# A change to a kernel

A Trainium2 kernel in Tile for eight cores. Each change is traced through the code before it is run; then its result is given, and at the end why.

## The inputs

From the reference program:

~~~python
kernel_name = 'mk_seq_preln_d1_jaxref_r4_509993'
~~~

The reference program's inputs, by name, type and shape, before any split over the cores:

~~~text
L0_attn_x: bfloat16 [4, 1024, 256]
L0_attn_qkv_w: bfloat16 [768, 256]
L0_attn_qkv_b: bfloat16 [768]
L0_attn_proj_w: bfloat16 [256, 256]
L0_attn_proj_b: bfloat16 [256]
L0_ffn_centroids: bfloat16 [8, 256]
L0_ffn_ln_g: bfloat16 [8, 256]
L0_ffn_ln_b: bfloat16 [8, 256]
L0_ffn_w1: bfloat16 [8, 1024, 256]
L0_ffn_b1: bfloat16 [8, 1024]
L0_ffn_w2: bfloat16 [8, 256, 1024]
L0_ffn_b2: bfloat16 [8, 256]
~~~

## The kernel

This version passes the check below. Parts that the changes do not touch are left out, as marked.

~~~python
import contextlib
import numpy as np
import concourse.bass as bass
import concourse.tile as tile
from concourse import mybir
from concourse.kernels.custom_comms.mesh import tile_mesh_allgather_device
from concourse.libnrt import PhysicalAddress, get_dma_mask_from_physical, logical_to_physical_core_id
BF = mybir.dt.bfloat16
F32 = mybir.dt.float32
I16 = mybir.dt.int16
I32 = mybir.dt.int32
ACTF = mybir.ActivationFunctionType
OP = mybir.AluOpType
AX = mybir.AxisListType
P = 128
D = 256
H = 16
S = 1024
Q = 512
E = 8
F = 1024
C = 64
WCOLS = 4360
GROUPS = [list(range(8))]
EPS = 1e-5
SAFE = 4 * (70 / 72) ** 2
OVN = C + 0.5
SHARD = ("core_a", "core_b", "hbm")
def input_shard_spec():
    return {
        "L0_attn_x": (("core_a", "core_b"), None, None),
        "L0_ffn_w1": (SHARD, None, None),
        "L0_ffn_w2": (SHARD, None, None),
        "L0_ffn_b1": (SHARD, None),
        "L0_ffn_b2": (SHARD, None),
        "L0_ffn_ln_g": (SHARD, None),
        "L0_ffn_ln_b": (SHARD, None),
    }
def _tables():
# ... lines 40 to 50 left out
    csk = np.tile(row, (4, 1))
    r = np.arange(P)[:, None]
    c = np.arange(64)[None, :]
    capq = np.stack([
        np.concatenate([np.where(r <= 2 * c + p, 1.0, 0.0), csk[:, p::2], 2.0 * r + p], axis=1) for p in range(2)
    ])
    perm = np.zeros((P, 256))
# ... lines 58 to 74 left out
    off = np.tile(256.0 * np.arange(E), (P, 2))
    hm = (np.arange(P)[:, None] // 32 == np.arange(16)[None, :] % 4).astype(np.float64)
    ioe = np.tile(8.0 - np.arange(E), (P, 2))
    consta = np.concatenate([ident, perm, dup], axis=1).astype(bf)
    constb = np.concatenate([upper, np.ones((P, P)), row0, lsel, off, ioe, hm], axis=1).astype(bf)
    slots = np.tile((np.arange(E)[:, None] * 256 + np.arange(C)[None, :]).reshape(1, -1), (P, 1)).astype(np.int16)
    return dict(csk=csk.astype(bf), capq=capq.astype(bf), consta=consta, constb=constb, slots=slots)
def kernel(tc: tile.TileContext, ins: dict, outs: list) -> None:
    nc = tc.nc
    out = outs[0]
    T = {k: nc.inline_tensor(v, name="tab_" + k) for k, v in _tables().items()}
# ... lines 86 to 89 left out
    with contextlib.ExitStack() as es:
        cp = es.enter_context(tc.sbuf_pool(name="const", bufs=1))
        wk = es.enter_context(tc.sbuf_pool(name="work", bufs=2))
        pp = es.enter_context(tc.sbuf_pool(name="pexp", bufs=8))
        psS = es.enter_context(tc.psum_pool(name="psS", bufs=2))
        psO = es.enter_context(tc.psum_pool(name="psO", bufs=1))
        psM = es.enter_context(tc.psum_pool(name="psM", bufs=3))
        def sb(shape, dt, name, pool=cp, **kw):
            kw.setdefault("tag", name)
            return pool.tile(shape, dt, name=name, **kw)
        def M(shape=(P, 512), dt=F32):
            return psM.tile(list(shape), dt, name="M")
        warm = sb([P, 1], F32, "warm")
        nc.vector.memset(warm[:], 0.0)
        mhalf = sb([P, 4], F32, "mhalf")
        nc.vector.memset(mhalf[:], -0.5)
        xk = sb([P, 8, D], BF, "xk")
        xv = x[0].rearrange("(t p) d -> p t d", p=P)
# ... lines 108 to 154 left out
        slots = sb([P, 512], I16, "slots")
# ... lines 156 to 162 left out
        bias = sb([P, 2, 4], F32, "bias")
# ... lines 164 to 173 left out
        attnT = sb([P, 4, Q], BF, "attnT")
        pwp = sb([P, 2, H, 32], BF, "pwp")
        projT = sb([P, 4, 272], BF, "projT")
        xqT = sb([P, 2, Q], BF, "xqT")
        cT = sb([P, 2, 16], BF, "cT")
        pbT = sb([P, 2], BF, "pbT")
        mv2 = sb([P, 4, 2], F32, "mv2")
        hat = sb([P, 4, D], BF, "hat")
        base = sb([P, 4, D], F32, "base", tag="xk")
        alpha = sb([P, 4], F32, "alpha")
        oh = sb([P, 4, 8], BF, "oh")
# ... lines 185 to 192 left out
        EN = mybir.EngineType
        def ln_stats(hf):
            for t in range(4 * hf, 4 * hf + 4):
                st = wk.tile([P, 6], F32, name="st")
                nc.vector.bn_stats(out=st[:], in_=xk[:, t, :])
                nc.vector.bn_aggr(out=mv[:, t, :], in_=st[:])
            r = sb([P, 4], F32, "l1_%d" % hf)
            nc.vector.tensor_scalar(out=r[:], in0=mv[:, 4 * hf:4 * hf + 4, 1], scalar1=EPS, scalar2=None, op0=OP.add)
            nc.gpsimd.tensor_tensor(out=r[:], in0=r[:], in1=mhalf[:], op=OP.pow)
            lnr[hf] = r
        lnr = {}
        def ln_xh(hf):
            r = lnr[hf]
            for tt in range(4):
                t = 4 * hf + tt
                nc.vector.tensor_scalar(out=xh[:, t, :], in0=xk[:, t, :], scalar1=mv[:, t, 0:1],
                                        scalar2=r[:, tt:tt + 1], op0=OP.subtract, op1=OP.mult)
        def ln_T(hf, d):
            ps = M((P, 512), BF)
            for tt in range(4):
                nc.tensor.transpose(out=ps[:, tt * P:(tt + 1) * P], in_=xh[:, 4 * hf + tt, d * P:(d + 1) * P],
                                    identity=ident)
            if d == 1 and hf == 0:
                nc.scalar.copy(out=xT[:, d, hf * 512:(hf + 1) * 512], in_=ps[:])
            else:
                nc.vector.tensor_copy(out=xT[:, d, hf * 512:(hf + 1) * 512], in_=ps[:])
        def qkw(qk):
            ps2 = psS.tile([P, 2, 512], F32, name="S")
            for d in range(2):
                for rt in range(2):
                    nc.tensor.matmul(out=ps2[:, d, rt * 256:(rt + 1) * 256],
                                     lhsT=wq[:, 2 * qk + rt, d * P:(d + 1) * P], rhs=perm, start=True, stop=True)
            nc.scalar.copy(out=wT[:, :, qk, :], in_=ps2[:])
        def qkbias():
            ps = M((P, 6), BF)
            nc.tensor.transpose(out=ps[:], in_=bq[:], identity=ident[0:6, 0:6])
            nc.vector.tensor_copy(out=bT[:], in_=ps[:])
            ps = M((P, 8))
            for qk in range(2):
                for g in range(4):
                    nc.tensor.matmul(out=ps[:, qk * 4 + g:qk * 4 + g + 1], lhsT=perm[:, (g % 2) * P:(g % 2 + 1) * P],
                                     rhs=bT[:, 2 * qk + g // 2:2 * qk + g // 2 + 1], start=True, stop=True)
            nc.vector.tensor_copy(out=bias[:].rearrange("p a b -> p (a b)"), in_=ps[:])
        qtmp = {}
        def do_k(hf, g):
            ps = M()
            for d in range(2):
                nc.tensor.matmul(out=ps[:], lhsT=wT[:, d, 1, g * P:(g + 1) * P],
                                 rhs=xT[:, d, hf * 512:(hf + 1) * 512], start=(d == 0), stop=(d == 1))
            nc.vector.scalar_tensor_tensor(out=k32[:, g, hf * 512:(hf + 1) * 512], in0=ps[:],
                                           scalar=bias[:, 1, g:g + 1], in1=csk[:, hf * 512:(hf + 1) * 512],
                                           op0=OP.add, op1=OP.mult)
        def do_q(hf, g):
            ps = M((P, 2, 256))
            for d in range(2):
                nc.tensor.matmul(out=ps[:, 0, :], lhsT=wT[:, d, 0, g * P:(g + 1) * P],
                                 rhs=xT[:, d, hf * 512:(hf + 1) * 512][:, bass.ds(parq, 256, 2)],
                                 start=(d == 0), stop=(d == 1))
            qt = wk.tile([P, 256], BF, name="qt")
            nc.vector.scalar_tensor_tensor(out=qt[:], in0=ps[:, 0, :], scalar=bias[:, 0, g:g + 1],
                                           in1=csq[:, hf * 256:(hf + 1) * 256], op0=OP.add, op1=OP.mult)
            qtmp[hf, g] = (ps, qt)
        def do_qdup(hf, g):
            ps, qt = qtmp.pop((hf, g))
            nc.tensor.matmul(out=ps[:, 1, :], lhsT=dup, rhs=qt[:], start=True, stop=True)
            nc.vector.tensor_copy(out=q32[:, g, hf * 256:(hf + 1) * 256], in_=ps[:, 1, :])
        def wv():
            ps = M((P, 2, D), BF)
            for d in range(2):
                for rt in range(2):
                    nc.tensor.transpose(out=ps[:, d, rt * P:(rt + 1) * P], in_=wq[:, 4 + rt, d * P:(d + 1) * P],
                                        identity=ident)
            nc.scalar.copy(out=wvT[:], in_=ps[:])
        def do_v(k2):
            ps = M((P, 2, D))
            for i in range(2):
                kt = 2 * k2 + i
                for d in range(2):
                    nc.tensor.matmul(out=ps[:, i, :], lhsT=xT[:, d, kt * P:(kt + 1) * P], rhs=wvT[:, d, :],
                                     start=(d == 0), stop=(d == 1))
            nc.vector.tensor_tensor(out=v32[:, 2 * k2:2 * k2 + 2, :, 0:16],
                                    in0=ps[:].rearrange("p i (h r) -> p i h r", r=16),
                                    in1=vb[:].rearrange("p (h r) -> p h r", r=16).unsqueeze(1).to_broadcast(
                                        [P, 2, H, 16]), op=OP.add)
        def w_small():
            ps = M((P, 12), BF)
            for d in range(2):
                nc.tensor.transpose(out=ps[:, 2 * d:2 * d + 2], in_=gb[:, d * P:(d + 1) * P], identity=ident[0:2, 0:2])
            nc.tensor.transpose(out=ps[:, 4:12], in_=b1o[:], identity=ident[0:8, 0:8])
            nc.vector.tensor_copy(out=gbT[:].rearrange("p a b -> p (a b)"), in_=ps[:, 0:4])
            nc.vector.tensor_copy(out=lnbT[:], in_=ps[:, 0:4].rearrange("p (a b) -> p a b", b=2)[:, :, 1])
            nc.vector.tensor_copy(out=b1T[:], in_=ps[:, 4:12])
# ... lines 285 to 315 left out
        def widths(hf, m):
            res = []
            o = 0
            for kt in (2 * m, 2 * m + 1):
                c0 = max(0, 64 * kt - 256 * hf)
                res.append((kt, c0, 256 - c0, o))
                o += 256 - c0
            return res, o
        stiles = {}
        def do_s(u):
            with tc.high_priority():
                do_s_(u)
        def do_e(u):
            with tc.high_priority():
                do_e_(u)
        def do_s_(u):
            hf, g, m, pr = u
            res, W = widths(hf, m)
            ps = psS.tile([P, 2, 512], F32, name="S")
            for kt, c0, w, o in res:
                for jj in range(2):
                    j = 2 * pr + jj
                    nc.tensor.matmul(out=ps[:, jj, o:o + w],
                                     lhsT=k32[32 * j:32 * j + 32, g, kt * P:(kt + 1) * P],
                                     rhs=q32[32 * j:32 * j + 32, g, hf * 256 + c0:hf * 256 + 256],
                                     start=True, stop=True)
            stiles[u] = ps
        def do_e_(u):
            hf, g, m, pr = u
            res, W = widths(hf, m)
            ps = stiles.pop(u)
            pt = pp.tile([P, 2, 512], BF, name="pt")
            nc.scalar.activation(out=pt[:, :, 0:W], in_=ps[:, :, 0:W], func=ACTF.Exp, scale=asc[:])
            if 2 * m >= 4 * hf:
                w0 = res[0][2]
                v = pt[:, :, 0:2 * w0].rearrange("p j (b c) -> p j b c", b=2)[:, :, :, 0:64]
                nc.gpsimd.tensor_tensor(out=v, in0=v,
                                        in1=cap.unsqueeze(1).unsqueeze(1).to_broadcast([P, 2, 2, 64]), op=OP.mult)
            ptiles[u] = pt
        otiles = {}
        def do_pv(hf, g, m):
            res, W = widths(hf, m)
            if m == 0:
                otiles[hf, g] = psO.tile([P, 256], F32, name="O")
            o_ = otiles[hf, g]
            pts = [ptiles.pop((hf, g, m, pr)) for pr in range(2)]
            for kt, c0, w, o in res:
                for j in range(4):
                    nc.tensor.matmul(out=o_[32 * j:32 * j + 32, c0:256], lhsT=v32[:, kt, 4 * g + j, :],
                                     rhs=pts[j // 2][:, j % 2, o:o + w], start=(kt == 0), stop=(kt == 4 * hf + 3),
                                     skip_group_check=True)
        ntmp = {}
        def norm_a(hf, g):
            o_ = otiles.pop((hf, g))
            oa = wk.tile([P, 256], BF, name="oa", bufs=5)
            nc.vector.tensor_copy(out=oa[:], in_=o_[:])
            ntmp[hf, g] = oa
        def norm_b(hf, g):
            oa = ntmp[hf, g]
            ps = M((P, 2, 4))
            for qt in range(2):
                nc.tensor.matmul(out=ps[:, qt, :], lhsT=oa[:, qt * P:(qt + 1) * P], rhs=lsel, start=True, stop=True)
            rl = wk.tile([P, 2, 4], BF, name="rl")
            with nc.allow_low_precision("reciprocal of the softmax sum feeds a bf16 product"):
                nc.vector.reciprocal(out=rl[:], in_=ps[:])
            rx = wk.tile([P, 2, 4, 32], BF, name="rx")
            nc.vector.tensor_copy(out=rx[:], in_=rl[:].unsqueeze(3).to_broadcast([P, 2, 4, 32]))
            ntmp[hf, g] = (oa, rx)
        def norm_c(hf, g):
            oa, rx = ntmp.pop((hf, g))
            lb = M((P, 256))
            for qt in range(2):
                nc.tensor.matmul(out=lb[:, qt * P:(qt + 1) * P],
                                 lhsT=rx[:, qt].rearrange("p a b -> p (a b)"), rhs=ident, start=True, stop=True)
            nc.vector.tensor_tensor(out=attnT[:, g, hf * 256:(hf + 1) * 256], in0=oa[:], in1=lb[:], op=OP.mult)
        chl = sb([E, 2, D], BF, "chl")
        def prep_0():
            nc.gpsimd.tensor_copy(out=pwp[:, :, :, 0:16], in_=pw[:].rearrange("p t (h r) -> p t h r", r=16))
            sm = sb([E, 1], F32, "sm")
            nc.vector.tensor_reduce(out=sm[:], in_=cen[:], axis=AX.X, op=OP.add)
            nc.vector.tensor_scalar(out=sm[:], in0=sm[:], scalar1=1.0 / D, scalar2=None, op0=OP.mult)
            cc_ = sb([E, D], F32, "cc_")
            nc.vector.tensor_scalar(out=cc_[:], in0=cen[:], scalar1=sm[:], scalar2=None, op0=OP.subtract)
            nc.vector.tensor_copy(out=chl[:, 0, :], in_=cc_[:])
            nc.vector.tensor_tensor(out=chl[:, 1, :], in0=cc_[:], in1=chl[:, 0, :], op=OP.subtract)
        def prep_T(dt):
            ps = M((P, 4, P), BF)
            for g in range(4):
                nc.tensor.transpose(out=ps[:, g, :],
                                    in_=pwp[:, dt, 4 * g:4 * g + 4, :].rearrange("p a b -> p (a b)"), identity=ident)
            nc.vector.tensor_copy(out=projT[:, :, dt * P:(dt + 1) * P], in_=ps[:])
        def prep_c():
            ps = M((P, 36), BF)
            for d in range(2):
                for i in range(2):
                    nc.tensor.transpose(out=ps[:, d * 16 + i * 8:d * 16 + i * 8 + 8],
                                        in_=chl[:, i, d * P:(d + 1) * P], identity=ident[0:8, 0:8])
            nc.tensor.transpose(out=ps[:, 32:34], in_=pbr[:], identity=ident[0:2, 0:2])
            nc.vector.tensor_copy(out=cT[:].rearrange("p a b -> p (a b)"), in_=ps[:, 0:32])
            nc.vector.tensor_copy(out=pbT[:], in_=ps[:, 32:34])
        def prep_cw():
            ps = M((P, 4, 8))
            for g in range(4):
                for i in range(4):
                    dt, hl = i // 2, i % 2
                    nc.tensor.matmul(out=ps[:, g, :],
                                     lhsT=pwp[:, dt, 4 * g:4 * g + 4, :].rearrange("p a b -> p (a b)"),
                                     rhs=cT[:, dt, hl * 8:hl * 8 + 8], start=(i == 0), stop=(i == 3))
            nc.vector.tensor_copy(out=projT[:, :, 256:264], in_=ps[:])
            nc.vector.tensor_tensor(out=projT[:, :, 264:272], in0=ps[:], in1=projT[:, :, 256:264], op=OP.subtract)
        def prep_x(d):
            ps = M((P, 4, P), BF)
            for t in range(4):
                nc.tensor.transpose(out=ps[:, t, :], in_=xq[:, t, d * P:(d + 1) * P], identity=ident)
            nc.vector.tensor_copy(out=xqT[:, d, :], in_=ps[:].rearrange("p a b -> p (a b)"))
        x2ps = {}
        def proj_pre(t):
            ps = M((P, 272))
            x2ps[t] = ps
            nc.tensor.matmul(out=ps[:, 0:256], lhsT=ident, rhs=xq[:, t, :], start=True, stop=False,
                             skip_group_check=True)
            nc.tensor.matmul(out=ps[:, 0:256], lhsT=row0, rhs=pb[:], start=False, stop=False, skip_group_check=True)
            for d in range(2):
                nc.tensor.matmul(out=ps[:, 256:272], lhsT=xqT[:, d, t * P:(t + 1) * P], rhs=cT[:, d, :],
                                 start=False, stop=False, skip_group_check=True)
                nc.tensor.matmul(out=ps[:, 256:272], lhsT=pbT[:, d:d + 1].to_broadcast([P, P]), rhs=cT[:, d, :],
                                 start=False, stop=False, skip_group_check=True)
        def proj_g(t, g):
            nc.tensor.matmul(out=x2ps[t][:], lhsT=attnT[:, g, t * P:(t + 1) * P], rhs=projT[:, g, :], start=False,
                             stop=(g == 3), skip_group_check=True)
        def proj_n(t, g):
            if ("norm", 0, g) not in done:
                assert any(q[3] == ("norm", 0, g) for q in fq), g
                need(("norm", 0, g))
            proj_g(t, g)
        gt = {}
        iv = ioe.rearrange("p (t e) -> p t e", e=8)
        def gate_a(hf):
            ts = [2 * hf, 2 * hf + 1]
            aff = wk.tile([P, 2, 8], F32, name="aff")
            for i, t in enumerate(ts):
                nc.vector.tensor_reduce(out=aff[:, i, :], in_=x2ps[t][:, 256:272].rearrange("p (a e) -> p e a", a=2),
                                        axis=AX.X, op=OP.add)
            mx = wk.tile([P, 2], F32, name="mx")
            nc.vector.tensor_reduce(out=mx[:], in_=aff[:], axis=AX.X, op=OP.max)
            sc = wk.tile([P, 2, 8], F32, name="sc")
            nc.vector.tensor_tensor(out=sc[:], in0=aff[:], in1=mx[:].unsqueeze(2).to_broadcast([P, 2, 8]), op=OP.is_ge)
            nc.vector.tensor_tensor(out=sc[:], in0=sc[:], in1=iv, op=OP.mult)
            fi = wk.tile([P, 2], F32, name="fi")
            nc.vector.tensor_reduce(out=fi[:], in_=sc[:], axis=AX.X, op=OP.max)
            o2 = oh[:, 2 * hf:2 * hf + 2, :]
            nc.vector.tensor_tensor(out=o2, in0=iv, in1=fi[:].unsqueeze(2).to_broadcast([P, 2, 8]), op=OP.is_equal)
            for t in ts:
                st = wk.tile([P, 6], F32, name="st")
                nc.vector.bn_stats(out=st[:], in_=x2ps[t][:, 0:256])
                nc.vector.bn_aggr(out=mv2[:, t, :], in_=st[:])
            gt[hf] = mx
        def gate_b(hf):
            ts = [2 * hf, 2 * hf + 1]
            mx = gt.pop(hf)
            o2 = oh[:, 2 * hf:2 * hf + 2, :]
            rk = M((P, 2, 8))
            nc.tensor.matmul(out=rk[:], lhsT=ident, rhs=off.rearrange("p (t e) -> p t e", e=8), start=True, stop=False,
                             skip_group_check=True)
            nc.tensor.matmul(out=rk[:], lhsT=upper, rhs=o2, start=False, stop=False, skip_group_check=True)
            nc.tensor.matmul(out=rk[:, 1, :], lhsT=ones, rhs=oh[:, 2 * hf, :], start=False, stop=True,
                             skip_group_check=True)
            var = mv2[:, 2 * hf:2 * hf + 2, 1]
            rh = wk.tile([P, 2], F32, name="rh")
            nc.vector.tensor_scalar(out=rh[:], in0=var, scalar1=1.0 + EPS, scalar2=EPS * EPS, op0=OP.mult, op1=OP.add)
            nc.gpsimd.tensor_tensor(out=rh[:], in0=rh[:], in1=mhalf[:, 0:2], op=OP.pow)
            p8 = wk.tile([P, 2, 8], F32, name="p8")
            nc.vector.tensor_tensor(out=p8[:], in0=rk[:], in1=o2, op=OP.mult)
            nc.vector.tensor_reduce(out=pos[:, 2 * hf:2 * hf + 2], in_=p8[:], axis=AX.X, op=OP.add)
            for t in ts:
                nc.vector.tensor_scalar(out=sel[:, t, :], in0=slots[:], scalar1=pos[:, t:t + 1], scalar2=None,
                                        op0=OP.is_equal)
            for i, t in enumerate(ts):
                nc.vector.tensor_scalar(out=hat[:, t, :], in0=x2ps[t][:, 0:256], scalar1=mv2[:, t, 0:1],
                                        scalar2=rh[:, i:i + 1], op0=OP.subtract, op1=OP.mult)
            rr = wk.tile([P, 2], F32, name="rr")
            nc.vector.tensor_scalar(out=rr[:], in0=var, scalar1=EPS, scalar2=None, op0=OP.add)
            nc.gpsimd.tensor_tensor(out=rr[:], in0=rr[:], in1=mhalf[:, 0:2], op=OP.pow)
            th = wk.tile([P, 2], F32, name="th")
            nc.gpsimd.tensor_tensor(out=th[:], in0=mx[:], in1=rr[:], op=OP.mult)
            mr = wk.tile([P, 2], F32, name="mr")
            nc.gpsimd.tensor_tensor(out=mr[:], in0=mv2[:, 2 * hf:2 * hf + 2, 0], in1=rr[:], op=OP.mult)
            r1 = wk.tile([P, 2], F32, name="r1")
            nc.gpsimd.tensor_scalar(out=r1[:], in0=rr[:], scalar1=1.0, scalar2=None, op0=OP.add)
            for i, t in enumerate(ts):
                nc.vector.tensor_scalar(out=base[:, t, :], in0=x2ps[t][:, 0:256], scalar1=r1[:, i:i + 1],
                                        scalar2=mr[:, i:i + 1], op0=OP.mult, op1=OP.subtract)
            gt[hf] = th
        def gate_alpha(hf):
            th = gt.pop(hf)
            nc.scalar.activation(out=th[:], in_=th[:], func=ACTF.Tanh, scale=0.5)
            nc.gpsimd.tensor_scalar(out=alpha[:, 2 * hf:2 * hf + 2], in0=th[:], scalar1=0.5, scalar2=0.5, op0=OP.mult,
                                    op1=OP.add)
        def gather(hf, d):
            ps = M()
            for i in range(2):
                t = 2 * hf + i
                nc.tensor.matmul(out=ps[:], lhsT=hat[:, t, d * P:(d + 1) * P], rhs=sel[:, t, :],
                                 start=(i == 0), stop=(i == 1))
            if hf == 1 and d == 1:
                nc.scalar.copy(out=xg[:, hf, d, :], in_=ps[:])
            else:
                nc.vector.tensor_copy(out=xg[:, hf, d, :], in_=ps[:])
        def mkselT(hf):
            ps = psM.tile([P, 4, 256], BF, name="M")
            for pr in range(4):
                for i in range(2):
                    nc.tensor.transpose(out=ps[:, pr, i * P:(i + 1) * P],
                                        in_=sel[:, 2 * hf + i, pr * P:(pr + 1) * P], identity=ident)
            if hf == 1:
                nc.scalar.copy(out=selT[:, hf], in_=ps[:])
            else:
                nc.vector.tensor_copy(out=selT[:, hf], in_=ps[:])
        hts = {}
        def ffn1(hf, e):
            if hf == 1 and e % 2 == 0:
                ps = psS.tile([P, 8, C], F32, name="S")
            else:
                ps = M((P, 8, C))
            for f in range(8):
                for d in range(2):
                    nc.tensor.matmul(out=ps[:, f, :],
                                     lhsT=every[:, e, d * 1024 + f * P:d * 1024 + (f + 1) * P],
                                     rhs=xg[:, hf, d, e * C:(e + 1) * C], start=(d == 0), stop=(d == 1))
            ht = wk.tile([P, 8, C], BF, name="ht", bufs=4)
            nc.vector.tensor_tensor(out=ht[:], in0=ps[:],
                                    in1=every[:, e, 4096:4104].unsqueeze(2).to_broadcast([P, 8, C]), op=OP.max)
            hts[hf, e] = ht
        def ffn2(hf, pr):
            ps = psO.tile([P, D], F32, name="O") if hf == 1 else M((P, D))
            h2 = [hts.pop((hf, 2 * pr + i)) for i in range(2)]
            for f in range(8):
                for i in range(2):
                    nc.tensor.matmul(out=ps[64 * i:64 * i + 64, :], lhsT=h2[i][:, f, :],
                                     rhs=every[:, 2 * pr + i, 2048 + f * 256:2048 + (f + 1) * 256],
                                     start=(f == 0), stop=(f == 7), skip_group_check=True)
            nc.vector.tensor_tensor(out=ysb[:, hf, pr, :], in0=ps[:], in1=cep[:, pr, :], op=OP.add)
        def mkcep():
            ev = every[:, :, 4104:4360].rearrange("p (r two) d -> p two r d", two=2)
            for i in range(2):
                nc.vector.tensor_copy(out=cep[64 * i:64 * i + 64], in_=ev[64 * i:64 * i + 64, i])
        def combine(hf, i):
            t = 2 * hf + i
            ps = M((P, D))
            for pr in range(4):
                nc.tensor.matmul(out=ps[:], lhsT=selT[:, hf, pr, i * P:(i + 1) * P], rhs=ysb[:, hf, pr, :],
                                 start=(pr == 0), stop=(pr == 3))
            nc.vector.scalar_tensor_tensor(out=fin[:, hf, i * D:(i + 1) * D], in0=ps[:], scalar=alpha[:, t:t + 1],
                                           in1=base[:, t, :], op0=OP.mult, op1=OP.add)
        def store(hf):
            ov = out.rearrange("b (t q two) d -> b q two t d", t=4, q=P, two=2)
            for b in range(4):
                for p2 in range(2):
                    c = 2 * b + p2
                    src = fin[:, hf, :] if c == 0 else allf[:, c, hf, :]
                    eng = nc.sync
                    eng.dma_start(out=ov[b][:, p2, 2 * hf:2 * hf + 2, :],
                                  in_=src.rearrange("p (t d) -> p t d", t=2))
# ... lines 579 to 582 left out
        def gram(qk):
            ps = M((P, 4, 32))
            for g in range(4):
                for j in range(4):
                    for d in range(2):
                        w = wT[:, d, qk, g * P + 32 * j:g * P + 32 * j + 32]
                        nc.tensor.matmul(out=ps[32 * j:32 * j + 32, g, :], lhsT=w, rhs=w, start=(d == 0),
                                         stop=(d == 1), skip_group_check=True)
            rs = wk.tile([P, 4], F32, name="rs")
            nc.vector.tensor_reduce(out=rs[:], in_=ps[:], axis=AX.X, op=OP.add, apply_absolute_value=True)
            b2 = wk.tile([P, 4], F32, name="b2")
            nc.gpsimd.tensor_tensor(out=b2[:], in0=bias[:, qk, :], in1=bias[:, qk, :], op=OP.mult)
            nc.gpsimd.tensor_tensor(out=rs[:], in0=rs[:], in1=b2[:], op=OP.add)
            nc.vector.tensor_reduce(out=gr[:, qk:qk + 1], in_=rs[:], axis=AX.X, op=OP.max)
        def gram_flag():
            g16 = wk.tile([P, 2], BF, name="g16")
            nc.vector.tensor_copy(out=g16[:], in_=gr[:])
            ps = M((P, 2, P))
            for qk in range(2):
                nc.tensor.matmul(out=ps[:, qk, :], lhsT=g16[:, qk:qk + 1].to_broadcast([P, P]), rhs=ident, start=True,
                                 stop=True)
            m2 = wk.tile([P, 2], F32, name="m2")
            nc.vector.tensor_reduce(out=m2[:], in_=ps[:], axis=AX.X, op=OP.max)
            nc.vector.tensor_tensor(out=atf[:], in0=m2[:, 0:1], in1=m2[:, 1:2], op=OP.mult)
            nc.vector.tensor_scalar(out=asc[:], in0=atf[:], scalar1=SAFE, scalar2=0.25, op0=OP.is_le, op1=OP.mult)
        def check(hf):
            ps = M((P, 8))
            for i in range(2):
                nc.tensor.matmul(out=ps[0:1, :], lhsT=ones[:, 0:1], rhs=oh[:, 2 * hf + i, :], start=(i == 0),
                                 stop=(i == 1))
            mn = wk.tile([1, 1], F32, name="mn")
            nc.vector.tensor_reduce(out=mn[:], in_=ps[0:1, :], axis=AX.X, op=OP.max)
            fl = wk.tile([1, 2], I32, name="fl")
            nc.gpsimd.tensor_scalar(out=fl[:, 0:1], in0=asc[0:1, :], scalar1=0.125, scalar2=None, op0=OP.is_lt)
            nc.gpsimd.tensor_scalar(out=fl[:, 1:2], in0=mn[:], scalar1=OVN, scalar2=None, op0=OP.is_gt)
            nc.gpsimd.tensor_tensor(out=fl[:, 1:2], in0=fl[:, 0:1], in1=fl[:, 1:2], op=OP.add)
            flags[hf] = fl
        def exact_attn(hf):
            qlim = wk.tile([P, 2], F32, name="qlim", bufs=1)
# ... lines 622 to 624 left out
            hm = wk.tile([P, 16], F32, name="hm", bufs=1)
# ... lines 626 to 632 left out
            qx = wk.tile([P, P], BF, name="qx", bufs=1)
            vx = wk.tile([P, 8, 32], BF, name="vx", bufs=1)
            sm4 = wk.tile([P, 4], F32, name="sm4", bufs=1)
            with tc.For_i(0, 2) as t:
                q0 = t * P + hf * 256
                nc.gpsimd.iota(mk[:], pattern=[[1, S]], base=0, channel_multiplier=0,
                               allow_small_or_imprecise_dtypes=True)
                nc.vector.tensor_scalar(out=mk[:], in0=mk[:], scalar1=qlim[:, bass.ds(t, 1)], scalar2=-4e9,
                                        op0=OP.is_gt, op1=OP.mult)
                with tc.For_i(0, 16) as h:
                    nc.vector.tensor_scalar(out=qx[:].unsqueeze(1), in0=q32[:, bass.ds(h // 4, 1), bass.ds(q0, P)],
                                            scalar1=hm[:, bass.ds(h, 1)], scalar2=None, op0=OP.mult)
                    nc.vector.tensor_copy(out=kx.unsqueeze(1), in_=k32[:, bass.ds(h // 4, 1), :])
                    nc.vector.tensor_copy(out=vx[:].unsqueeze(2), in_=v32[:, :, bass.ds(h, 1), :])
                    ps = psS.tile([P, 2, 512], F32, name="S")
                    for c in range(2):
                        nc.tensor.matmul(out=ps[:, c, :], lhsT=qx[:], rhs=kx[:, c * 512:(c + 1) * 512], start=True,
                                         stop=True)
                    nc.vector.tensor_tensor(out=sx[:], in0=ps[:].rearrange("p a b -> p (a b)"), in1=mk[:], op=OP.add)
                    nc.vector.tensor_reduce(out=sm4[:, 0:1], in_=sx[:], axis=AX.X, op=OP.max)
                    nc.vector.tensor_scalar(out=sm4[:, 1:2], in0=sm4[:, 0:1], scalar1=-0.25, scalar2=None,
                                            op0=OP.mult)
                    nc.scalar.activation(out=px[:], in_=sx[:], func=ACTF.Exp, bias=sm4[:, 1:2], scale=0.25)
                    nc.vector.tensor_reduce(out=sm4[:, 2:3], in_=px[:], axis=AX.X, op=OP.add)
                    nc.vector.reciprocal(out=sm4[:, 3:4], in_=sm4[:, 2:3])
                    nc.vector.tensor_scalar(out=px[:], in0=px[:], scalar1=sm4[:, 3:4], scalar2=None, op0=OP.mult)
                    pt_ = M((P, 8, P), BF)
                    for kt in range(8):
                        nc.tensor.transpose(out=pt_[:, kt, :], in_=px[:, kt * P:(kt + 1) * P], identity=ident)
                    nc.scalar.copy(out=pT[:], in_=pt_[:])
                    po = psO.tile([P, 32], F32, name="O")
                    for kt in range(8):
                        nc.tensor.matmul(out=po[:], lhsT=pT[:, kt, :], rhs=vx[:, kt, :], start=(kt == 0),
                                         stop=(kt == 7))
                    nc.vector.tensor_copy(out=ao[:, bass.ds(h * 32, 32)], in_=po[:])
                pa = M((P, 4, P), BF)
                for g in range(4):
                    nc.tensor.transpose(out=pa[:, g, :], in_=ao[:, g * P:(g + 1) * P], identity=ident)
                nc.vector.tensor_copy(out=attnT[:, :, bass.ds(q0, P)], in_=pa[:])
            for t in (2 * hf, 2 * hf + 1):
                proj_pre(t)
                for g in range(4):
                    proj_g(t, g)
            gate_a(hf)
            gate_b(hf)
            gate_alpha(hf)
        def exact_ffn(hf):
            ts = (2 * hf, 2 * hf + 1)
            hT = sb([P, 2, 256], BF, "hT", tag="wq")
            acc = sb([P, 2, D], F32, "acc", tag="csk")
            nc.vector.memset(acc[:], 0.0)
            ps = M((P, 2, 256), BF)
            for d in range(2):
                for i, t in enumerate(ts):
                    nc.tensor.transpose(out=ps[:, d, i * P:(i + 1) * P], in_=hat[:, t, d * P:(d + 1) * P],
                                        identity=ident)
            nc.vector.tensor_copy(out=hT[:], in_=ps[:])
            hx = wk.tile([P, 256], BF, name="hx", bufs=1)
            nb = wk.tile([P, 1], F32, name="nb", bufs=1)
            yx = sb([P, 2, D], F32, "yx", tag="w2n")
            ohf = wk.tile([P, 2], F32, name="ohf", bufs=1)
            with tc.For_i(0, E) as e:
                nc.vector.tensor_copy(out=yx[:], in_=every[:, bass.ds(e, 1), 4104:4360].to_broadcast([P, 2, D]))
                nc.vector.tensor_copy(out=ohf[:].unsqueeze(2), in_=oh[:, ts[0]:ts[0] + 2, bass.ds(e, 1)])
                with tc.For_i(0, 8) as f:
                    def ev(o, w):
                        return every[:, bass.ds(e, 1), bass.ds(o, w)].rearrange("p a b -> p (a b)")
                    ph = M((P, 256))
                    for d in range(2):
                        nc.tensor.matmul(out=ph[:], lhsT=ev(f * P + d * 1024, P), rhs=hT[:, d, :], start=(d == 0),
                                         stop=(d == 1))
                    nc.vector.tensor_copy(out=nb[:], in_=ev(f + 4096, 1))
                    nc.vector.tensor_scalar(out=hx[:], in0=ph[:], scalar1=nb[:], scalar2=None, op0=OP.max)
                    py = M((P, 2, D))
                    for i in range(2):
                        nc.tensor.matmul(out=py[:, i, :], lhsT=hx[:, i * P:(i + 1) * P], rhs=ev(f * 256 + 2048, 256),
                                         start=True, stop=True)
                    nc.vector.tensor_tensor(out=yx[:], in0=yx[:], in1=py[:], op=OP.add)
                for i in range(2):
                    nc.vector.scalar_tensor_tensor(out=acc[:, i, :], in0=yx[:, i, :], scalar=ohf[:, i:i + 1],
                                                   in1=acc[:, i, :], op0=OP.mult, op1=OP.add)
            for i, t in enumerate(ts):
                nc.vector.scalar_tensor_tensor(out=fin[:, hf, i * D:(i + 1) * D], in0=acc[:, i, :],
                                               scalar=alpha[:, t:t + 1], in1=base[:, t, :], op0=OP.mult, op1=OP.add)
        def guard(hf):
            fl = flags.pop(hf)
            ENG = [EN.PE, EN.Activation, EN.DVE, EN.Pool, EN.SP]
            va = nc.values_load(fl[0:1, 1:2], engines=ENG, skip_runtime_bounds_check_because="only compared")
            with tc.If(va > 0):
                vs = nc.values_load(fl[0:1, 0:1], engines=ENG, skip_runtime_bounds_check_because="only compared")
                with tc.If(vs > 0):
                    exact_attn(hf)
                exact_ffn(hf)
# ... lines 726 to 728 left out
        def add(cost, fn, *a, tag=None):
            fq.append((cost, fn, a, tag))
        def run1():
            c, fn, a, tag = fq.popleft()
            fn(*a)
            done.add(tag)
            return c
        def pump(b):
            while fq and b > 0:
                if fq[0][1] is norm_b and fq[0][2] not in ntmp:
                    break
                if fq[0][1] is mkcep and n < 32:
                    break
                b -= run1()
        def need(tag):
            while tag not in done and fq:
                run1()
        units = [(0, g, m, pr) for g in range(4) for m in range(2) for pr in range(2)]
        units += [(1, g, m, pr) for g in range(4) for m in range(4) for pr in range(2)]
        cc = es.enter_context(tc.collective(replica_groups=GROUPS, shared_outs=[every[:], allf[:]], sems=3))
        with tc.manual_schedule(engines={EN.PE, EN.Activation, EN.DVE, EN.Pool}):
            nc.scalar.activation(out=warm[:], in_=warm[:], func=ACTF.Exp)
            nc.gpsimd.memset(v32[:], 0.0)
            nc.gpsimd.memset(v32[:, :, :, 16:17], 1.0)
            qkw(1)
            ln_stats(0)
# ... lines 755 to 776 left out
            done.add("vA")
            nc.gpsimd.memset(pwp[:], 0.0)
            ln_stats(1)
            prep_0()
        with contextlib.nullcontext():
            def gath():
                inc = cc.remote_dma_broadcast_einops(every[:], mine[:], remote_sem=cc.sems[2],
                                                     repeat="R p f -> S p R f")
                cc.wait_inc(cc.sems[2], inc, acquire=[every[:]])
# ... lines 786 to 799 left out
            for g in range(4):
# ... lines 801 to 812 left out
                            add(.22, prep_T, 1)
                        if gg == 2:
                            add(.1, prep_c)
                    add(.2, prep_x, 0)
                    add(.3, prep_cw)
                    add(.2, prep_x, 1)
                if g == 1:
                    for t in range(2):
                        add(.3, proj_pre, t)
                        for gg in range(4):
                            add(.11, proj_g, t, gg)
                    add(.4, gate_a, 0)
                    add(.4, gate_b, 0)
                    add(0., gate_alpha, 0)
            for d in range(2):
                add(.43, gather, 0, d)
            add(.43, mkselT, 0)
            add(0., mkcep)
            for pr in range(4):
                add(.43, ffn1, 0, 2 * pr)
                if pr > 0:
                    add(.43, ffn2, 0, pr - 1)
                add(.43, ffn1, 0, 2 * pr + 1)
            add(.86, ffn2, 0, 3)
            add(0., check, 0)
            add(.43, combine, 0, 0)
            add(.43, combine, 0, 1)
            add(0., guard, 0)
            pend = []
            def flush(k):
                while len(pend) > k:
                    hf, g, m = pend.pop(0)
                    if hf == 0 and g == 0:
                        need("vA")
                    if hf == 1 and g == 0 and m == 2:
                        need("vB")
                    do_pv(hf, g, m)
                    if m == (1 if hf == 0 else 3):
                        norm_a(hf, g)
                        if hf == 1 and g < 3:
                            i = min(1, len(fq))
                            fq.insert(i, (.1, norm_b, (hf, g), None))
                            fq.insert(min(i + 2, len(fq)), (.1, norm_c, (hf, g), ("norm", hf, g)))
            for n, u in enumerate(units):
                do_e(u)
                if n == 16:
                    flush(0)
                if n + 2 < len(units):
                    v = units[n + 2]
                    if v[2] == 0 and v[3] == 0 and v[:2] != (0, 0):
                        need(("qk", v[0], v[1]))
                    do_s(v)
                if u[3] == 1:
                    pend.append(u[:3])
                    flush(1)
                pump(.35)
            flush(0)
            while fq:
                run1()
            for t in (2, 3):
                proj_pre(t)
                for gg in range(3):
                    proj_g(t, gg)
            norm_b(1, 3)
            norm_c(1, 3)
            for t in (2, 3):
                proj_g(t, 3)
            gate_a(1)
            gate_b(1)
            for d in range(2):
                gather(1, d)
            mkselT(1)
            gate_alpha(1)
            check(1)
            ffn1(1, 0)
            ffn1(1, 1)
            for pr in range(4):
                if pr < 3:
                    ffn1(1, 2 * pr + 2)
                    ffn1(1, 2 * pr + 3)
                ffn2(1, pr)
            combine(1, 0)
            combine(1, 1)
            guard(1)
        for hf in range(2):
            for arm in tc.SwitchCoreId([EN.Pool, EN.SP], n=128):
                rank = arm.logical % 8
                if rank == 0:
# ... lines 901 to 905 left out
                    store(hf)
                else:
                    dst = logical_to_physical_core_id(arm.logical - rank)
                    pa = PhysicalAddress.from_phys(dst)
# ... lines 910 to 912 left out
~~~

## The check

Each version is built for the chip and then run in the instruction-level simulator with its race detector on. The run must end, and the outputs must be finite and agree with the reference within bounds. A version can fail by a data race, a semaphore race, a deadlock, NaN or inf, wrong values, a read of memory that it has not written, or a refusal by the build. The simulator fills memory that was never written with NaN and refuses most reads of bytes that still belong to an earlier tile. Tile gives a tile its slot at its first write; tiles of one tag take their slots in the order in which the code first writes them, while other ready work may be reordered; a deadlock over slots is found when the kernel is built. The race detector takes semaphore waits and drains, with what follows from them, as order. Queue order serves between TensorE's matmuls and transposes, except in the row-tile case below; on another engine it does not order a compute instruction's write after an earlier compute instruction's read, whatever the distance. It also counts as data races, when nothing orders them, two engines on one PSUM bank and 32-partition quadrant, reads included; two matmuls from different row tiles of one tiling mode into one bank and quadrant; and two Pool instructions in which different Q7 cores both read or both write the same 16 partitions, the cores being counted from each operand's start partition. A wait on an engine's compute instruction covers its earlier compute instructions. Most reads of SBUF or PSUM bytes last written under another tensor's name are refused, padding included.

## Change 1, to the kernel above

~~~diff
--- before.py
+++ after.py
@@ -23,6 +23,7 @@
 WCOLS = 4360
 GROUPS = [list(range(8))]
 EPS = 1e-5
+PRE = 4
 SAFE = 4 * (70 / 72) ** 2
 OVN = C + 0.5
 SHARD = ("core_a", "core_b", "hbm")
@@ -430,19 +431,23 @@
             nc.vector.tensor_copy(out=xqT[:, d, :], in_=ps[:].rearrange("p a b -> p (a b)"))
         x2ps = {}
         def proj_pre(t):
-            ps = M((P, 272))
+            ps = M((P, 264)) if t < 2 else psS.tile([P, 264], F32, name="S")
             x2ps[t] = ps
             nc.tensor.matmul(out=ps[:, 0:256], lhsT=ident, rhs=xq[:, t, :], start=True, stop=False,
                              skip_group_check=True)
             nc.tensor.matmul(out=ps[:, 0:256], lhsT=row0, rhs=pb[:], start=False, stop=False, skip_group_check=True)
             for d in range(2):
-                nc.tensor.matmul(out=ps[:, 256:272], lhsT=xqT[:, d, t * P:(t + 1) * P], rhs=cT[:, d, :],
-                                 start=False, stop=False, skip_group_check=True)
-                nc.tensor.matmul(out=ps[:, 256:272], lhsT=pbT[:, d:d + 1].to_broadcast([P, P]), rhs=cT[:, d, :],
-                                 start=False, stop=False, skip_group_check=True)
+                for i in range(2):
+                    nc.tensor.matmul(out=ps[:, 256:264], lhsT=xqT[:, d, t * P:(t + 1) * P],
+                                     rhs=cT[:, d, 8 * i:8 * i + 8], start=False, stop=False, skip_group_check=True)
+                for i in range(2):
+                    nc.tensor.matmul(out=ps[:, 256:264], lhsT=pbT[:, d:d + 1].to_broadcast([P, P]),
+                                     rhs=cT[:, d, 8 * i:8 * i + 8], start=False, stop=False, skip_group_check=True)
         def proj_g(t, g):
-            nc.tensor.matmul(out=x2ps[t][:], lhsT=attnT[:, g, t * P:(t + 1) * P], rhs=projT[:, g, :], start=False,
-                             stop=(g == 3), skip_group_check=True)
+            nc.tensor.matmul(out=x2ps[t][:], lhsT=attnT[:, g, t * P:(t + 1) * P], rhs=projT[:, g, 0:264], start=False,
+                             stop=False, skip_group_check=True)
+            nc.tensor.matmul(out=x2ps[t][:, 256:264], lhsT=attnT[:, g, t * P:(t + 1) * P], rhs=projT[:, g, 264:272],
+                             start=False, stop=(g == 3), skip_group_check=True)
         def proj_n(t, g):
             if ("norm", 0, g) not in done:
                 assert any(q[3] == ("norm", 0, g) for q in fq), g
@@ -452,27 +457,36 @@
         iv = ioe.rearrange("p (t e) -> p t e", e=8)
         def gate_a(hf):
             ts = [2 * hf, 2 * hf + 1]
-            aff = wk.tile([P, 2, 8], F32, name="aff")
+            mx = wk.tile([P, 2], F32, name="mx")
             for i, t in enumerate(ts):
-                nc.vector.tensor_reduce(out=aff[:, i, :], in_=x2ps[t][:, 256:272].rearrange("p (a e) -> p e a", a=2),
-                                        axis=AX.X, op=OP.add)
-            mx = wk.tile([P, 2], F32, name="mx")
-            nc.vector.tensor_reduce(out=mx[:], in_=aff[:], axis=AX.X, op=OP.max)
+                nc.vector.tensor_reduce(out=mx[:, i:i + 1], in_=x2ps[t][:, 256:264], axis=AX.X, op=OP.max)
             sc = wk.tile([P, 2, 8], F32, name="sc")
-            nc.vector.tensor_tensor(out=sc[:], in0=aff[:], in1=mx[:].unsqueeze(2).to_broadcast([P, 2, 8]), op=OP.is_ge)
-            nc.vector.tensor_tensor(out=sc[:], in0=sc[:], in1=iv, op=OP.mult)
+            for i, t in enumerate(ts):
+                nc.vector.scalar_tensor_tensor(out=sc[:, i, :], in0=x2ps[t][:, 256:264], scalar=mx[:, i:i + 1],
+                                               in1=iv[:, i, :], op0=OP.is_ge, op1=OP.mult)
             fi = wk.tile([P, 2], F32, name="fi")
             nc.vector.tensor_reduce(out=fi[:], in_=sc[:], axis=AX.X, op=OP.max)
             o2 = oh[:, 2 * hf:2 * hf + 2, :]
             nc.vector.tensor_tensor(out=o2, in0=iv, in1=fi[:].unsqueeze(2).to_broadcast([P, 2, 8]), op=OP.is_equal)
+            gt[hf] = mx
+        def gate_s(hf):
+            ts = [2 * hf, 2 * hf + 1]
+            sts = []
             for t in ts:
                 st = wk.tile([P, 6], F32, name="st")
                 nc.vector.bn_stats(out=st[:], in_=x2ps[t][:, 0:256])
+                sts.append(st)
+            for t, st in zip(ts, sts):
                 nc.vector.bn_aggr(out=mv2[:, t, :], in_=st[:])
-            gt[hf] = mx
-        def gate_b(hf):
-            ts = [2 * hf, 2 * hf + 1]
-            mx = gt.pop(hf)
+            var = mv2[:, 2 * hf:2 * hf + 2, 1]
+            rh = wk.tile([P, 2], F32, name="rh")
+            nc.vector.tensor_scalar(out=rh[:], in0=var, scalar1=1.0 + EPS, scalar2=EPS * EPS, op0=OP.mult, op1=OP.add)
+            nc.gpsimd.tensor_tensor(out=rh[:], in0=rh[:], in1=mhalf[:, 0:2], op=OP.pow)
+            nm = wk.tile([P, 2], F32, name="nm")
+            nc.gpsimd.tensor_tensor(out=nm[:], in0=mv2[:, 2 * hf:2 * hf + 2, 0], in1=rh[:], op=OP.mult)
+            nc.gpsimd.tensor_scalar(out=nm[:], in0=nm[:], scalar1=-1.0, scalar2=None, op0=OP.mult)
+            gt["rh", hf] = rh, nm
+        def gate_rank(hf):
             o2 = oh[:, 2 * hf:2 * hf + 2, :]
             rk = M((P, 2, 8))
             nc.tensor.matmul(out=rk[:], lhsT=ident, rhs=off.rearrange("p (t e) -> p t e", e=8), start=True, stop=False,
@@ -480,21 +494,30 @@
             nc.tensor.matmul(out=rk[:], lhsT=upper, rhs=o2, start=False, stop=False, skip_group_check=True)
             nc.tensor.matmul(out=rk[:, 1, :], lhsT=ones, rhs=oh[:, 2 * hf, :], start=False, stop=True,
                              skip_group_check=True)
-            var = mv2[:, 2 * hf:2 * hf + 2, 1]
-            rh = wk.tile([P, 2], F32, name="rh")
-            nc.vector.tensor_scalar(out=rh[:], in0=var, scalar1=1.0 + EPS, scalar2=EPS * EPS, op0=OP.mult, op1=OP.add)
-            nc.gpsimd.tensor_tensor(out=rh[:], in0=rh[:], in1=mhalf[:, 0:2], op=OP.pow)
+            gt["rk", hf] = rk
+        def gate_sel(hf):
+            ts = [2 * hf, 2 * hf + 1]
+            o2 = oh[:, 2 * hf:2 * hf + 2, :]
+            rk = gt.pop(("rk", hf))
             p8 = wk.tile([P, 2, 8], F32, name="p8")
             nc.vector.tensor_tensor(out=p8[:], in0=rk[:], in1=o2, op=OP.mult)
             nc.vector.tensor_reduce(out=pos[:, 2 * hf:2 * hf + 2], in_=p8[:], axis=AX.X, op=OP.add)
             for t in ts:
                 nc.vector.tensor_scalar(out=sel[:, t, :], in0=slots[:], scalar1=pos[:, t:t + 1], scalar2=None,
                                         op0=OP.is_equal)
-            for i, t in enumerate(ts):
-                nc.vector.tensor_scalar(out=hat[:, t, :], in0=x2ps[t][:, 0:256], scalar1=mv2[:, t, 0:1],
-                                        scalar2=rh[:, i:i + 1], op0=OP.subtract, op1=OP.mult)
+        def gate_hat(hf):
+            rh, nm = gt.pop(("rh", hf))
+            t = 2 * hf
+            nc.vector.tensor_scalar(out=hat[:, t, :], in0=x2ps[t][:, 0:256], scalar1=mv2[:, t, 0:1],
+                                    scalar2=rh[:, 0:1], op0=OP.subtract, op1=OP.mult)
+            nc.scalar.activation(out=hat[:, t + 1, :], in_=x2ps[t + 1][:, 0:256], func=ACTF.Identity,
+                                 bias=nm[:, 1:2], scale=rh[:, 1:2])
+        def gate_base(hf):
+            ts = [2 * hf, 2 * hf + 1]
+            mx = gt.pop(hf)
+            var = mv2[:, 2 * hf:2 * hf + 2, 1]
             rr = wk.tile([P, 2], F32, name="rr")
-            nc.vector.tensor_scalar(out=rr[:], in0=var, scalar1=EPS, scalar2=None, op0=OP.add)
+            nc.gpsimd.tensor_scalar(out=rr[:], in0=var, scalar1=EPS, scalar2=None, op0=OP.add)
             nc.gpsimd.tensor_tensor(out=rr[:], in0=rr[:], in1=mhalf[:, 0:2], op=OP.pow)
             th = wk.tile([P, 2], F32, name="th")
             nc.gpsimd.tensor_tensor(out=th[:], in0=mx[:], in1=rr[:], op=OP.mult)
@@ -505,12 +528,16 @@
             for i, t in enumerate(ts):
                 nc.vector.tensor_scalar(out=base[:, t, :], in0=x2ps[t][:, 0:256], scalar1=r1[:, i:i + 1],
                                         scalar2=mr[:, i:i + 1], op0=OP.mult, op1=OP.subtract)
-            gt[hf] = th
-        def gate_alpha(hf):
-            th = gt.pop(hf)
             nc.scalar.activation(out=th[:], in_=th[:], func=ACTF.Tanh, scale=0.5)
             nc.gpsimd.tensor_scalar(out=alpha[:, 2 * hf:2 * hf + 2], in0=th[:], scalar1=0.5, scalar2=0.5, op0=OP.mult,
                                     op1=OP.add)
+        def gate_all(hf):
+            gate_a(hf)
+            gate_s(hf)
+            gate_rank(hf)
+            gate_sel(hf)
+            gate_hat(hf)
+            gate_base(hf)
         def gather(hf, d):
             ps = M()
             for i in range(2):
@@ -533,7 +560,7 @@
                 nc.vector.tensor_copy(out=selT[:, hf], in_=ps[:])
         hts = {}
         def ffn1(hf, e):
-            if hf == 1 and e % 2 == 0:
+            if hf == 1 and e % 2 == 1:
                 ps = psS.tile([P, 8, C], F32, name="S")
             else:
                 ps = M((P, 8, C))
@@ -673,9 +700,7 @@
                 proj_pre(t)
                 for g in range(4):
                     proj_g(t, g)
-            gate_a(hf)
-            gate_b(hf)
-            gate_alpha(hf)
+            gate_all(hf)
         def exact_ffn(hf):
             ts = (2 * hf, 2 * hf + 1)
             hT = sb([P, 2, 256], BF, "hT", tag="wq")
@@ -822,22 +847,20 @@
                         for gg in range(4):
                             add(.11, proj_g, t, gg)
                     add(.4, gate_a, 0)
-                    add(.4, gate_b, 0)
-                    add(0., gate_alpha, 0)
+                    add(.0, gate_s, 0)
+                    add(.1, gate_rank, 0)
+                    add(.0, gate_sel, 0)
+                    add(.0, gate_hat, 0)
+                    add(.0, gate_base, 0)
             for d in range(2):
                 add(.43, gather, 0, d)
             add(.43, mkselT, 0)
             add(0., mkcep)
-            for pr in range(4):
-                add(.43, ffn1, 0, 2 * pr)
-                if pr > 0:
-                    add(.43, ffn2, 0, pr - 1)
-                add(.43, ffn1, 0, 2 * pr + 1)
-            add(.86, ffn2, 0, 3)
             add(0., check, 0)
-            add(.43, combine, 0, 0)
-            add(.43, combine, 0, 1)
-            add(0., guard, 0)
+            for e in range(PRE):
+                add(.53, ffn1, 0, e)
+                if e % 2 and e > 2:
+                    add(1.1, ffn2, 0, e // 2 - 1)
             pend = []
             def flush(k):
                 while len(pend) > k:
@@ -866,26 +889,50 @@
                     pend.append(u[:3])
                     flush(1)
                 pump(.35)
-            flush(0)
+            with tc.high_priority():
+                flush(0)
             while fq:
                 run1()
+        rest = []
+        for e in range(PRE, 8):
+            rest.append((ffn1, 0, e))
+            if e % 2 and e > 2:
+                rest.append((ffn2, 0, e // 2 - 1))
+        rest += [(ffn2, 0, 3), (combine, 0, 0), (combine, 0, 1)]
+        def fill(n=1):
+            for _ in range(n):
+                if rest:
+                    f, *a = rest.pop(0)
+                    f(*a)
+        with tc.manual_schedule(engines={EN.PE, EN.Activation, EN.DVE, EN.Pool}):
             for t in (2, 3):
                 proj_pre(t)
                 for gg in range(3):
                     proj_g(t, gg)
             norm_b(1, 3)
+            fill()
             norm_c(1, 3)
+            fill()
             for t in (2, 3):
                 proj_g(t, 3)
             gate_a(1)
-            gate_b(1)
+            gate_s(1)
+            fill()
+            gate_rank(1)
+            gate_sel(1)
+            fill()
+            gate_hat(1)
+            fill()
             for d in range(2):
                 gather(1, d)
+            fill(2)
+            ffn1(1, 0)
+            gate_base(1)
+            ffn1(1, 1)
+            fill(99)
             mkselT(1)
-            gate_alpha(1)
             check(1)
-            ffn1(1, 0)
-            ffn1(1, 1)
+            guard(0)
             for pr in range(4):
                 if pr < 3:
                     ffn1(1, 2 * pr + 2)
~~~

### Trace

1. The hunks, in order.
- `PRE = 4`: a host-side count.
- `proj_pre`/`proj_g`: x2 tile is 264 columns wide. It stays in tag M for t < 2 and moves to tag S for t = 2, 3. The hi and lo affinity products now sum in columns 256:264.
- `gate_a`: reads the affinity from PSUM, and `aff` goes.
- `gate_b` is split into `gate_s`, `gate_rank`, `gate_sel`, `gate_hat`, `gate_base`. New tile `nm`; one `hat` tile is now written by ScalarE; `rr` is now added on Pool. `gate_alpha` folds into `gate_base`.
- `ffn1`: for half 1 the odd experts take S and the even ones take M.
- `exact_attn` calls `gate_all`.
- The queue keeps `check(0)` and four experts. The remaining half-0 work is in `rest`.
- `flush(0)` gets high priority. The tail is in a second `manual_schedule`, and `guard(0)` comes after `check(1)`.

2. Is the PSUM sum of columns 256:264 started correctly? The first matmul, `out=ps[:, 0:256] ... start=True`, clears the written-bits of the whole 2 KiB bank, as the Trainium skill's PSUM page states. 264 fp32 are 1056 bytes, so the columns lie in that bank. The first write of 256:264 (d=0, i=0) finds clear bits and overwrites. The next seven add: xqT hi and lo, then pbT hi and lo, for two d.
In `proj_g`, `projT[:, g, 0:264]` adds main columns and hi weights; `projT[:, g, 264:272]` adds lo weights. The old reduce over a=2 formed the same hi+lo sum.

3. Columns 0:256 never receive a `stop=True`, since only the 8-column matmul carries `stop=(g == 3)`. Does a read of 0:256 then fail? The same PSUM page says last_mm behaves as 0x0, and each of these matmuls has `skip_group_check=True`. A synchronised read sees the completed sum. No value changes.

4. New `gate_a`. `mx[:, i:i+1]` is reduced from PSUM for each of i = 0, 1, so both columns are written. `scalar_tensor_tensor` has one PSUM tensor (`x2ps[t][:, 256:264]`), a `[P,1]` fp32 scalar and SBUF `iv[:, i, :]`, so only one input is PSUM. The maximum compares equal to itself with is_ge, and `iv` holds 8 - e, so the chosen expert is the first maximum as before. `sc` is fully written before the reduce to `fi`.

5. `gate_s`. Two `st` tiles live together: `st` has the pool's bufs=2, and both `bn_aggr` follow. No third is asked for. `rh` = var*(1+EPS)+EPS² to the power -0.5, as before. `nm` = -(mean*rh), on Pool. Its operands `mv2`, `rh`, `nm` are SBUF and start at partition 0, so each Q7 core keeps its own 16 partitions. `rr` on Pool reads `var`, also SBUF. All legal.

6. `gate_hat`. ScalarE computes Identity(x*rh + nm) = (x - mean)*rh for t+1. `bias=nm[:, 1:2]` and `scale=rh[:, 1:2]` match the second t. DVE at that time reads `x2ps[t]`, another tile and so another bank. Next, can `gate_base` on DVE read `x2ps[t+1]` while ScalarE still reads it? That is one PSUM tensor and two engines; Tile serialises same-bank accesses of two engines within a tensor, reads included. The two engines write separate `hat` slices. No conflict.

7. Slots of S (2). In the tail `proj_pre(2)` and `proj_pre(3)` take both, and the last readers are in `gate_base(1)`. The next S is `ffn1(1, 1)`, written after `gate_base(1)`; `ffn1(1, 0)` before it takes M because `e % 2 == 1` is false. Had e = 0 kept S, a fixed order would have stuck. From there (1,3), (1,5), (1,7) use S, each read by its own max. PSUM: S is 2 × 2 banks, O is 1, M is 3, total 8, unchanged.

8. Slots of M (3). Half 0: x2ps[0], x2ps[1] and `rk` fill all three, until `gate_sel` reads `rk` and `gate_base` reads x2. If `norm_b(1, g)` is inserted between `gate_rank` and `gate_sel`, its M waits, but `gate_sel` needs no M and this section is reorderable, so `rk` is freed. In the tail x2 is in S; the M tiles are norm_b, ffn1(0,4), norm_c, ffn1(0,5), ffn2(0,1), rk, and so on, each read by work written before the third M after it. Open M tiles never exceed the slots.

9. Slots of `ht` (bufs=4). In the queue: experts 0 to 3, four live, then `ffn2(0,0)` frees two. `rest` is ffn1 4, 5, ffn2 1, ffn1 6, 7, ffn2 2, ffn2 3, combine, combine. The fills give: 4 after norm_b, 5 after norm_c (live 2,3,4,5), ffn2(0,1) after gate_s (live 4,5), 6, 7 (four live), then `fill(2)` runs ffn2(0,2) and ffn2(0,3), leaving none. `ffn1(1,0)` and `ffn1(1,1)` then make two; the final loop goes to four and frees two each trip. At pr = 3 only (1,6) and (1,7) remain. No fifth.

10. Is every tail operand produced earlier? `mkcep` stands in the queue ahead of ffn2, and `while fq: run1()` drains it. `xg[:,0]` and `selT[:,0]` come from queued gather and mkselT. `norm_a(1,3)` is in `flush(0)`, before `norm_b(1,3)`. `proj_g` for gg < 3 needs norm_c(1, 0..2), inserted in fq and drained. For half 1, `gate_sel` and `gate_hat` precede `gather(1,d)`; `gate_base` precedes `combine(1, ·)`.

11. `guard(0)` after `check(1)`. `fl` has two slots: check(0) and check(1) take one each, so half 0's flags survive. Both `combine(0, ·)` run in `fill(99)`, before guard(0), so the exact path still overwrites `fin[:, 0]` last. Its x2 tiles for t = 0, 1 use M, with `rk` as third; S and O are free for its loops. Tiles held over it, `ht` of (1,0) and (1,1), are not allocated inside it. `gate_all(0)` rewrites only half-0 slices, whose fast-path readers are already written. In exact_attn(1) x2 takes two S slots after the loop's S is consumed.
Some overlay tags in exact_attn are left out (lines 622-632); the printed exact_ffn tags `wq`, `csk`, `w2n` belong to early weights and tables. No verdict rests on the unseen ones.

12. Does the fixed order form a cycle? Walk PE: norm_b, ffn1, norm_c wait on earlier DVE work; `gate_rank` waits on `oh` from `gate_a`; `gather` waits on DVE/ACT hat, whose Pool inputs come from `gate_s`. `gate_base` on Pool needs `mv2` and `mx`, both earlier; Tanh on ScalarE follows Pool's `th`. All producers precede consumers in program order. Control flow inside `manual_schedule` (`tc.If`, `For_i` in guard) is new; the Trainium skill does not say anything against it, and no printed line decides it.

13. Weighing: no value, slot or bank fault follows from the printed lines. The riskiest new access is x2 in S for t = 2, 3, closed by the parity change and by `gate_base(1)` standing before `ffn1(1, 1)`. Residual doubt lies in branches under the fixed schedule and in unseen overlays. The forecast is that the version passes.

Verdict before the run: it passes the check (chance of passing: 75 in 100).

### Result

The version passed the check.

## Why change 1 passed

A near version deadlocked:

~~~text
concourse.bass_interp.DeadlockException: Deadlock detected!
Tile S_1731 (needed by I-1732, InstMatmult from kernel.py::569) is waiting for a slot of tag 'S' (without tag= or offset=, a tile's tag is its name) of pool 'psS' (bufs=2); all of that tag's slots are held by S_1512, S_1529.
If the tiles on a line above must be live at the same time, raise bufs= for their tag or give some of them another tag.
Core 0, ins I-1733, InstMatmult from kernel.py::569 deadlocked waiting for instruction I-1732, InstMatmult from kernel.py::569 to start in instruction I-1733
[cut]
~~~

From that version to this one:

~~~diff
--- before.py
+++ after.py
@@ -561,5 +561,5 @@
         hts = {}
         def ffn1(hf, e):
-            if hf == 1 and e % 2 == 0:
+            if hf == 1 and e % 2 == 1:
                 ps = psS.tile([P, 8, C], F32, name="S")
             else:
~~~

The place that could most easily have broken is tag S, which has two slots (`bufs=2`). Change 1 puts x2 for t = 2, 3 there: `ps = M((P, 264)) if t < 2 else psS.tile([P, 264], F32, name="S")`. Both slots then stay taken until `gate_base(1)` makes its last reads, `in0=x2ps[t][:, 0:256]`.

The fixed tail writes `ffn1(1, 0)`, then `gate_base(1)`, then `ffn1(1, 1)`. With `if hf == 1 and e % 2 == 1:`, expert 0 takes an M slot and the first new S tile belongs to expert 1, after the release.

The near version had `e % 2 == 0`. There `ffn1(1, 0)` asks for S ahead of `gate_base(1)`. Its message says a matmul's tile S_1731 waits while all slots "are held by S_1512, S_1529": x2 for t = 2 and 3, the last S tiles written before `ffn1(1, 0)`. The names bear this out: they lie 17 apart, which is the 16 matmuls that the tail writes for t = 2 (ten in `proj_pre`, six in three calls of `proj_g`) and the next tile. In the manual schedule PE stays at that matmul. The release needs `gate_base(1)`, whose DVE work stands behind the same expert's `op=OP.max`, which needs the matmul: a cycle.

The deciding rule comes from the message and the code: a tile waits until a slot of its tag is released, and a fixed order must not place the releasing reads behind work that needs the waiting tile. That deadlock gives no program, so nothing reaches a chip.

The trace in hindsight. Step 7 decided it, and even named the near version's failure: "Had e = 0 kept S, a fixed order would have stuck."

Step 9's counts hold: `ffn2(0,0)` is queued at e = 3 and frees 0 and 1, and `fill(2)` takes exactly `ffn2(0,2)` and `ffn2(0,3)`. Step 8's order of M tiles holds too, since `gate_s(1)` and its `fill()` precede `gate_rank(1)`.

Step 11 set the left-out overlays aside; step 12 left control flow under the manual schedule open, which the pass settles for the simulator's inputs.

To carry over. When long-lived PSUM tiles move to another tag inside a fixed schedule, list that tag's next allocations in written order and check that the reads that release its slots come before the first one that needs a slot.
